# A change to a kernel

A Trainium2 kernel in Tile for eight cores. Each change is traced through the code before it is run; then its result is given, and at the end why.

## The inputs

From the reference program:

~~~python
kernel_name = 'mk_vit_tower_cls_d1_tok_img512_r4_8c1fb7'
~~~

The reference program's inputs, by name, type and shape, before any split over the cores:

~~~text
x: bfloat16 [32, 1, 128, 128]
cls_tok: bfloat16 [1, 1, 128]
L0_tok_W1_w: bfloat16 [128, 256]
L0_tok_W1_b: bfloat16 [128]
L0_tok_W1_sw: bfloat16 [128, 256]
L0_tok_W1_sb: bfloat16 [128]
L0_tok_W2_w: bfloat16 [128, 256]
L0_tok_W2_b: bfloat16 [128]
L0_tok_W2_sw: bfloat16 [128, 256]
L0_tok_W2_sb: bfloat16 [128]
L0_tok_W3_w: bfloat16 [128, 128]
L0_tok_W3_b: bfloat16 [128]
L0_tok_eps_in1: bfloat16 [256]
L0_tok_eps_out1: bfloat16 [128]
L0_tok_eps_in2: bfloat16 [256]
L0_tok_eps_out2: bfloat16 [128]
L0_attn_Wq: bfloat16 [128, 128]
L0_attn_bq: bfloat16 [128]
L0_attn_Wk: bfloat16 [128, 128]
L0_attn_bk: bfloat16 [128]
L0_attn_Wv: bfloat16 [128, 128]
L0_attn_bv: bfloat16 [128]
L0_attn_Wo: bfloat16 [128, 128]
L0_attn_bo: bfloat16 [128]
L0_attn_rel_k: bfloat16 [137, 16]
L0_attn_rel_v: bfloat16 [137, 16]
L0_ffn_Wr: bfloat16 [8, 128]
L0_ffn_br: bfloat16 [8]
L0_ffn_W1: bfloat16 [8, 128, 256]
L0_ffn_b1: bfloat16 [8, 256]
L0_ffn_W2: bfloat16 [8, 256, 128]
L0_ffn_b2: bfloat16 [8, 128]
~~~

## The kernel

This version passes the check below.

~~~python
import math
import ml_dtypes
import numpy as np
from concourse import bass, mybir
from concourse.libnrt import (
    PhysicalAddress,
    get_dma_mask_from_physical,
    logical_to_physical_core_id,
)
BF = mybir.dt.bfloat16
F32 = mybir.dt.float32
AF = mybir.ActivationFunctionType
OP = mybir.AluOpType
AX = mybir.AxisListType
B = 4
T = 65
N = B * T
H = 8
GS = (16, 16, 16, 12, 5)
G0 = (0, 16, 32, 48, 60)
QG = 16
NG = 5
SCALE = 1.0 / math.sqrt(128.0)
SAFE = 60.0
def input_shard_spec():
    return {"x": (("core_a", "core_b", "hbm"), None, None, None)}
def _np_consts():
    ident = np.eye(128)
    cen = np.eye(128) - 1.0 / 128
    mean = np.full((128, 128), 1.0 / 128)
    oneq = np.zeros((128, 4, 128))
    for j in range(4):
        oneq[:, j, 32 * j : 32 * j + 32] = 1
    hm = np.zeros((128, H, QG))
    for h in range(H):
        hm[h * 16 : h * 16 + 16, h] = 1.0
    par = np.zeros((128, 2))
    for p in range(128):
        par[p, (p // 16) % 2] = 1.0
    pos = np.arange(64, dtype=np.float32)[:, None]
    div = np.exp(np.arange(0, 128, 2, dtype=np.float32) * (-math.log(10000.0) / 128))
    ang = pos * div
    pe = np.stack([np.sin(ang), np.cos(ang)], axis=-1).reshape(64, 128)
    pet = np.concatenate([np.zeros((128, 1)), pe.T], axis=1)
    petl = pet - pet.astype(ml_dtypes.bfloat16).astype(np.float64)
    parts = [("ident", ident), ("cen", cen), ("mean", mean), ("pet", pet), ("petl", petl), ("par", par),
             ("oneq", oneq.reshape(128, 512)), ("hm", hm.reshape(128, H * QG))]
    cols, o = {}, 0
    for n, p in parts:
        cols[n] = (o, o + p.shape[1])
        o += p.shape[1]
    c = np.concatenate([p for _, p in parts], axis=1)
    return np.ascontiguousarray(c.astype(ml_dtypes.bfloat16)), cols
def _bc(ap, dim, n):
    a = [list(d) for d in ap.ap]
    a.insert(dim, [0, n])
    return bass.AP(ap.tensor, ap.offset, a)
def _dram(t, offset, dims):
    ap = t[:] if not isinstance(t, bass.AP) else t
    return bass.AP(ap.tensor, ap.offset + offset, [list(d) for d in dims])
def kernel(tc, ins, outs):
    nc = tc.nc
    I = {k.replace("L0_", ""): v for k, v in ins.items()}
    cst_np, ccol = _np_consts()
    cst_d = nc.inline_tensor(cst_np, name="cst_d")
    nck = cst_np.shape[1]
    out = outs[0]
    def flat(name):
        a = I[name]
        return a[tuple(slice(None) for _ in a.shape)]
    with (
        tc.sbuf_pool(name="sb", bufs=1) as sb,
        tc.sbuf_pool(name="rot", bufs=3) as rot,
        tc.psum_pool(name="psa", bufs=1) as psa,
        tc.psum_pool(name="ps", bufs=6) as psp,
        nc.allow_non_contiguous_dma(reason="small vectors as columns"),
    ):
        def psum(shape, name, dt=F32):
            return psp.tile(shape, dt, tag="ps", name=name)
        def t(shape, name, dt=BF):
            return sb.tile(shape, dt, name=name)
        every = t([T, 8, 512], "every")
        cst = t([128, nck], "cst")
        epc = t([128, 6], "epc")
        bsc = t([128, 4], "bsc")
        w1, w2, s1, s2 = (t([128, 256], n) for n in ("w1", "w2", "s1", "s2"))
        w3 = t([128, 128], "w3")
        xr = t([32, 2048], "xr")
        tokc = t([128, 2], "tokc")
        qkc = t([128, 4], "qkc")
        b1c = t([128, 8, 2], "b1c")
        wq, wk, wv, wo = (t([128, 128], n) for n in ("wq", "wk", "wv", "wo"))
        rk = t([65, 2, 16], "rk")
        rv = t([65, 65, 16], "rv")
        wrt = t([128, 8], "wrt")
        brr = t([T, 8], "brr")
        f1 = t([128, 8, 128, 2], "f1")
        f2 = t([128, 8, 2, 128], "f2")
        b2r = t([128, 128], "b2r")
        NP = 3 * T + 128
        hns = [t([128, NP], f"hn{i}") for i in range(2)]
        kT = t([128, NP], "kT")
        u = t([128, B, T], "u")
        comb = t([T, 160], "comb")
        rkt = t([128, 192], "rkt")
        eps5 = t([128, 1], "eps5", F32)
        tiny = t([128, 1], "tiny", F32)
        rvr = t([65, 65, H, 16], "rvr")
        def col(name, r=1):
            return _dram(flat(name), 0, [[1, 128], [128, r]])
        c0 = ccol["par"][1]
        sy, ac, gp = nc.sync, nc.scalar, nc.gpsimd
        PEE, ACE, DVE = mybir.EngineType.PE, mybir.EngineType.Activation, mybir.EngineType.DVE
        order = tc.manual_schedule(engines={PEE, ACE, DVE, mybir.EngineType.Pool})
        order.__enter__()
        wz = t([128, 512], "wz")
        nc.vector.memset(wz[:], 0.0)
        nc.vector.memset(b2r[:], 0.0)
        sy.dma_start(out=epc[:, 4:5], in_=col("tok_eps_out1"))
        ac.dma_start(out=epc[:, 5:6], in_=col("tok_eps_out2"))
        gp.dma_start(out=epc[:, 0:2], in_=col("tok_eps_in1", 2))
        ac.dma_start(out=epc[:, 2:4], in_=col("tok_eps_in2", 2))
        sy.dma_start(out=xr[:], in_=_dram(I["x"][:, :, :, :], 0, [[2048, 32], [1, 2048]]))
        sy.dma_start(out=cst[:, 0:c0], in_=cst_d[:, 0:c0])
        sy.dma_start(out=w1[:], in_=flat("tok_W1_w"))
        sy.dma_start(out=s1[:], in_=flat("tok_W1_sw"))
        sy.dma_start(out=w2[:], in_=flat("tok_W2_w"))
        sy.dma_start(out=s2[:], in_=flat("tok_W2_sw"))
        gp.dma_start(out=tokc[:, 0:1], in_=col("tok_W3_b"))
        gp.dma_start(out=tokc[:, 1:2], in_=_dram(I["cls_tok"][:, :, :], 0, [[1, 128], [1, 1]]))
        gp.dma_start(out=bsc[:, 0:1], in_=col("tok_W1_b"))
        gp.dma_start(out=bsc[:, 1:2], in_=col("tok_W1_sb"))
        gp.dma_start(out=bsc[:, 2:3], in_=col("tok_W2_b"))
        gp.dma_start(out=bsc[:, 3:4], in_=col("tok_W2_sb"))
        sy.dma_start(out=w3[:], in_=flat("tok_W3_w"))
        sy.dma_start(out=rk[:], in_=_dram(flat("attn_rel_k"), 64, [[16, 65], [65 * 16, 2], [1, 16]]))
        sy.dma_start(out=rv[:], in_=_dram(flat("attn_rel_v"), 64, [[16, 65], [16, 65], [1, 16]]))
        sy.dma_start(out=wq[:], in_=flat("attn_Wq"))
        sy.dma_start(out=wk[:], in_=flat("attn_Wk"))
        gp.dma_start(out=qkc[:, 0:1], in_=col("attn_bq"))
        sy.dma_start(out=cst[:, c0:nck], in_=cst_d[:, c0:nck])
        sy.dma_start(out=wv[:], in_=flat("attn_Wv"))
        sy.dma_start(out=wo[:], in_=flat("attn_Wo"))
        sy.dma_start(out=qkc[:, 2:3], in_=col("attn_bv"))
        sy.dma_start(out=qkc[:, 3:4], in_=col("attn_bo"))
        sy.dma_start(out=wrt[:], in_=_dram(flat("ffn_Wr"), 0, [[1, 128], [128, 8]]))
        sy.dma_start(out=brr[:], in_=_dram(flat("ffn_br"), 0, [[0, T], [1, 8]]))
        sy.dma_start(out=b1c[:], in_=_dram(flat("ffn_b1"), 0, [[2, 128], [256, 8], [1, 2]]))
        sy.dma_start(out=f1[:], in_=_dram(flat("ffn_W1"), 0, [[256, 128], [32768, 8], [1, 256]]))
        sy.dma_start(out=f2[:], in_=_dram(flat("ffn_W2"), 0, [[256, 128], [32768, 8], [1, 256]]))
        sy.dma_start(out=b2r[0:8, :], in_=flat("ffn_b2"))
        cc_ = lambda n: cst[:, ccol[n][0] : ccol[n][1]]
        ident, cen, mean, pet, petl = (cc_(n) for n in ("ident", "cen", "mean", "pet", "petl"))
        oneq = cc_("oneq").rearrange("p (j m) -> p j m", j=4)
        hm = cc_("hm").rearrange("p (h q) -> p h q", h=H)
        mm = nc.tensor.matmul
        ts = nc.vector.tensor_scalar
        tt = nc.vector.tensor_tensor
        stt = nc.vector.scalar_tensor_tensor
        act = nc.scalar.activation
        vcopy = nc.vector.tensor_copy
        def acc(o_, l_, r_, start=False, stop=False):
            mm(o_, l_, r_, start=start, stop=stop, skip_group_check=True)
        def warm(n, width=512):
            wp = psum([128, 512], nc.get_next_instruction_name().replace("-", "_"))
            for _ in range(n):
                mm(wp[:, 0:width], wz[:, 0:128], wz[:, 0:width], start=True, stop=True)
        warm(8)
        nc.scalar.preload_act_table_set("natural_log_exp_and_others")
        nc.vector.memset(eps5[:], 1e-5)
        nc.vector.memset(tiny[:], 1e-36)
        for z in (*hns, kT):
            nc.vector.memset(z[:, N:NP], 0.0)
        nc.vector.memset(rkt[:, 130:192], 0.0)
        sq = t([128, NP], "sq")
        ych = t([128, 2, NP], "ych")
        nc.vector.memset(sq[:, N:NP], 0.0)
        nc.vector.memset(ych[:, :, N:NP], 0.0)
        nc.vector.memset(u[:, :, 0:1], 0.0)
        nc.vector.memset(comb[:, 32:160], 0.0)
        ax = t([128, 6], "ax", F32)
        tt(out=ax[:], in0=epc[:], in1=epc[:], op=OP.mult)
        act(out=ax[:], in_=ax[:], func=AF.Ln, bias=tiny[:, 0:1])
        act(out=ax[:], in_=ax[:], func=AF.Exp, scale=-0.25)
        nc.scalar.preload_act_table(AF.Mish)
        xw = t([32, 8, 16, 16], "xw")
        fx = t([128, 6], "fx", F32)
        bn = t([128, 2], "bn", F32)
        diag = [t([128, 128], f"diag{i}") for i in range(2)]
        wn = [t([128, 2, 128], f"wn{i}") for i in range(2)]
        xT = t([128, 2, 256], "xT")
        vcopy(out=xw[:], in_=xr[:].rearrange("p (py wx px) -> p wx py px", wx=8, px=16))
        tt(out=fx[:], in0=ax[:], in1=epc[:], op=OP.mult)
        for i in range(2):
            ts(out=diag[i][:], in0=ident, scalar1=fx[:, 4 + i : 5 + i], scalar2=None, op0=OP.mult)
        xp = psum([128, 2, 8, 32], "xp", BF)
        for c in range(2):
            for wx in range(8):
                nc.tensor.transpose(
                    xp[:, c, wx, :], xw[:, wx, 8 * c : 8 * c + 8, :].rearrange("p a b -> p (a b)"),
                    ident[0:32, 0:32])
        tws = []
        for i, (w, s) in enumerate(((w1, s1), (w2, s2))):
            t1 = psum([128, 2, 128], f"t1_{i}")
            t2 = psum([128, 2, 128], f"t2_{i}")
            for c in range(2):
                mm(t1[:, c, :], w[:, c * 128 : c * 128 + 128], ident, start=c == 0, stop=c == 1)
            for c in range(2):
                mm(t2[:, c, :], s[:, c * 128 : c * 128 + 128], diag[i][:], start=c == 0, stop=c == 1)
            wt = t([128, 2, 128], f"wt{i}")
            nc.scalar.copy(out=wt[:], in_=t1[:])
            tws.append((wt, t2))
        vcopy(out=xT[:].rearrange("p c (bh wx) -> p c bh wx", wx=8), in_=xp[:].rearrange("p c wx bh -> p c bh wx"))
        w3t = t([128, 2, 128], "w3t")
        w3p = psum([128, 2, 128], "w3p")
        mm(w3p[:, 0, :], w3[:], cen, start=True, stop=False)
        mm(w3p[:, 1, :], w3[:], ident, start=False, stop=True)
        nc.scalar.copy(out=w3t[:], in_=w3p[:])
        def scaled(i):
            for c in range(2):
                stt(out=wn[i][:, c, :], in0=tws[i][1][:, c, :], scalar=fx[:, 2 * i + c : 2 * i + c + 1],
                    in1=tws[i][0][:, c, :], op0=OP.mult, op1=OP.add)
            stt(out=bn[:, i : i + 1], in0=bsc[:, 2 * i + 1 : 2 * i + 2], scalar=fx[:, 4 + i : 5 + i],
                in1=bsc[:, 2 * i : 2 * i + 1], op0=OP.mult, op1=OP.add)
        scaled(0)
        scaled(1)
        tokf = t([128, 2], "tokf", F32)
        gp.tensor_copy(out=tokf[:], in_=tokc[:])
        base = t([128, T], "base", F32)
        gp.tensor_scalar(out=base[:], in0=pet, scalar1=tokf[:, 0:1], scalar2=None, op0=OP.add)
        gp.tensor_tensor(out=base[:], in0=base[:], in1=petl, op=OP.add)
        gp.tensor_copy(out=base[:, 0:1], in_=tokf[:, 1:2])
        bases = [t([128, T], f"base{i}") for i in range(2)]
        gp.tensor_copy(out=bases[0][:], in_=base[:])
        gp.tensor_tensor(out=bases[1][:], in0=base[:], in1=bases[0][:], op=OP.subtract)
        rkr = t([65, 2, H, 16], "rkr")
        gp.tensor_copy(out=rkr[:], in_=_bc(rk[:], 2, H))
        for a0, a1 in ((49, 65),):
            gp.tensor_copy(out=rvr[:, a0:a1], in_=_bc(rv[:, a0:a1, :], 2, H))
        ycw = psa.tile([128, 512], F32, name="yc")
        yc = ycw[:, 0:N]
        yfw = psa.tile([128, 512], F32, name="yf")
        yf = yfw[:, 0:N]
        ycv = yc.rearrange("p (b t) -> p b t", b=B)
        yfv = yf.rearrange("p (b t) -> p b t", b=B)
        def idle(n, width=252):
            for _ in range(n):
                acc(yfw[:, N : N + width], wz[:, 0:128], wz[:, 0:width])
        gps = psum([128, 256], "gps")
        ips = psum([128, 256], "ips")
        for c in range(2):
            mm(gps[:], wn[0][:, c, :], xT[:, c, :], start=c == 0, stop=c == 1)
        for c in range(2):
            mm(ips[:], wn[1][:, c, :], xT[:, c, :], start=c == 0, stop=c == 1)
        for i in range(2):
            acc(ycv, cen, _bc(bases[i][:], 1, B), start=i == 0)
            acc(yfv, ident, _bc(bases[i][:], 1, B), start=i == 0)
        idle(2)
        gate = t([128, 256], "gate", F32)
        act(out=gate[:], in_=gps[:], func=AF.Mish, bias=bn[:, 0:1])
        nc.scalar.preload_act_table_set("natural_log_exp_and_others")
        stt(out=u[:, :, 1:T], in0=ips[:].rearrange("p (b l) -> p b l", b=B), scalar=bn[:, 1:2],
            in1=gate[:].rearrange("p (b l) -> p b l", b=B), op0=OP.add, op1=OP.mult)
        uf = u[:].rearrange("p b t -> p (b t)")
        acc(yc, w3t[:, 0, :], uf, stop=True)
        acc(yf, w3t[:, 1, :], uf)
        rkp = psum([128, 2, 65], "rkp")
        for i in range(2):
            mm(rkp[:, i, :], rkr[:, i].rearrange("p h d -> p (h d)"), ident[0:65, 0:65], start=i == 0, stop=i == 1)
        qkf = t([128, 4], "qkf", F32)
        parf = t([128, 2], "parf", F32)
        b1f = t([128, 16], "b1f", F32)
        wos = t([128, 1], "wos", F32)
        wop = t([128, 2, 2, 128], "wop")
        bof = t([128, 2], "bof", F32)
        bob = t([128, 1], "bob")
        ycb = t([128, N], "ycb")
        amax = t([128, 3], "amax", F32)
        qp = psum([128, N], "qp")
        kp = psum([128, N], "kp")
        sq0 = t([128, N], "sq0")
        lnv = t([128, N], "lnv", F32)
        rs0 = t([128, N], "rs0", F32)
        act(out=sq0[:], in_=yc, func=AF.Square)
        vp0 = psum([128, N], "var0")
        mm(vp0[:], mean, sq0[:], start=True, stop=True)
        vcopy(out=ycb[:], in_=yc)
        act(out=lnv[:], in_=vp0[:], func=AF.Ln, bias=eps5[:, 0:1])
        mm(qp[:], wq[:], ycb[:], start=True, stop=True)
        mm(kp[:], wk[:], ycb[:], start=True, stop=True)
        act(out=rs0[:], in_=lnv[:], func=AF.Exp, scale=-0.5)
        nc.scalar.copy(out=rkt[:, 0:130].rearrange("p (a b) -> p a b", a=2), in_=rkp[:])
        vcopy(out=qkf[:, 0:1], in_=qkc[:, 0:1])
        kpc = t([128, N], "kpc", F32)
        vcopy(out=kpc[:], in_=kp[:])
        idle(11)
        qn = t([128, N], "qn", F32)
        qb = t([128, B, T], "qb")
        qbf = qb[:].rearrange("p b t -> p (b t)")
        tt(out=qn[:], in0=qp[:], in1=rs0[:], op=OP.mult)
        ts(out=qbf, in0=qn[:], scalar1=qkf[:, 0:1], scalar2=None, op0=OP.add)
        gp.tensor_tensor(out=kT[:, 0:N], in0=kpc[:], in1=rs0[:], op=OP.mult)
        hn = hns[0]
        gp.tensor_tensor(out=hn[:, 0:N], in0=ycb[:], in1=rs0[:], op=OP.mult)
        for a0, a1 in ((33, 49), (17, 33), (5, 17), (0, 5)):
            gp.tensor_copy(out=rvr[:, a0:a1], in_=_bc(rv[:, a0:a1, :], 2, H))
        gp.memset(every[0:1, 0, 0:2], 0.0)
        qms, sps = [], []
        def mkq(g):
            n, q0 = GS[g], G0[g]
            qm = t([128, B, H, n], f"qm{g}")
            tt(out=qm[:], in0=_bc(qb[:, :, q0 : q0 + n], 2, H), in1=_bc(hm[:, :, 0:n], 1, B), op=OP.mult)
            qms.append(qm)
        mkq(0)
        mkq(1)
        nc.vector.tensor_reduce(out=amax[:, 2:3], in_=rkt[:, 0:130], axis=AX.X, op=OP.max, apply_absolute_value=True)
        for i, a in enumerate((qbf, kT[:, 0:N])):
            nc.vector.tensor_reduce(out=amax[:, i : i + 1], in_=a, axis=AX.X, op=OP.max, apply_absolute_value=True)
        bnd = t([128, 1], "bnd")
        stt(out=bnd[:], in0=amax[:, 1:2], scalar=amax[:, 2:3], in1=amax[:, 0:1], op0=OP.add, op1=OP.mult)
        for g in range(2, NG):
            mkq(g)
        v = t([T, B, 128], "v")
        for g in range(NG):
            t0, n = G0[g], GS[g]
            if g == 2:
                bp = psum([128, H], "bp")
                mm(bp[:], _bc(bnd[:], 1, 128)[:, :, 0], hm[:, :, 0], start=True, stop=True)
                top_b = t([1, 1], "top_b", F32)
                nc.vector.tensor_reduce(out=top_b[:], in_=bp[0:1], axis=AX.X, op=OP.max)
                flag = t([1, 1], "flag", mybir.dt.int32)
                ts(out=flag[:], in0=top_b[:], scalar1=SAFE / SCALE, scalar2=None, op0=OP.is_gt)
            qm = qms[g]
            if g == 2:
                vp = psum([128, B, 128], "vp")
                for b in range(B):
                    acc(vp[:, b, :], hn[:, b * T : b * T + 128], wv[:], start=b == 0, stop=b == B - 1)
            sp = psum([128, B, H, n], f"s{g}")
            for b in range(B):
                acc(sp[:, b], kT[:, b * T : b * T + 128], qm[:, b], start=b == 0)
            spv = sp[:].rearrange("p b h q -> p (b h) q")
            qmv = qm[:].rearrange("p b h q -> p (b h) q")
            for j in range(n):
                tk = t0 + j
                acc(spv[:, :, j], rkt[:, 64 - tk : 192 - tk], qmv[:, :, j], stop=j == n - 1)
            sps.append(sp)
        unsafe = nc.vector.value_load(flag[0:1, 0:1], min_val=0, max_val=1)
        F = B * H * QG
        with tc.If(unsafe == 1):
            sc = t([96, NG, F], "sc", F32)
            sx = t([96, NG * F], "sx", F32)
            mx = t([96, NG * F // 32], "mx", F32)
            mq = t([32, NG * F // 32], "mq", F32)
            nc.vector.memset(sc[:], -3e38)
            for g in range(NG):
                vcopy(out=sc[0:T, g, 0 : B * H * GS[g]], in_=sps[g][0:T].rearrange("p b h q -> p (b h q)"))
            nc.vector.transpose(out=sx[:], in_=sc[:].rearrange("p g f -> p (g f)"))
            nc.vector.reduce_max(out=mx[:], in_=sx[:].rearrange("p (k c) -> p k c", c=32), axis=AX.X)
            for q in (32, 64):
                vcopy(out=mq[:], in_=mx[q : q + 32])
                tt(out=mx[0:32], in0=mx[0:32], in1=mq[:], op=OP.max)
            vcopy(out=sx[0:32].rearrange("p (k c) -> p k c", c=32), in_=_bc(mx[0:32], 2, 32))
            mb = t([96, NG, F], "mb", F32)
            nc.vector.transpose(out=mb[0:32].rearrange("p g f -> p (g f)"), in_=sx[0:32])
            for q in (32, 64):
                vcopy(out=mb[q : q + 32], in_=mb[0:32])
            for g in range(NG):
                tt(out=sps[g][0:T].rearrange("p b h q -> p (b h q)"), in0=sc[0:T, g, 0 : B * H * GS[g]],
                   in1=mb[0:T, g, 0 : B * H * GS[g]], op=OP.subtract)
        vcopy(out=parf[:], in_=cc_("par"))
        vcopy(out=b1f[:], in_=b1c[:].rearrange("p e c -> p (e c)"))
        nc.vector.reduce_sum(out=wos[:], in_=wo[:], axis=AX.X)
        ts(out=wos[:], in0=wos[:], scalar1=-1.0 / 128, scalar2=None, op0=OP.mult)
        for p in range(2):
            ts(out=wop[:, 0, p, :], in0=wo[:], scalar1=wos[:, 0:1], scalar2=parf[:, p : p + 1],
               op0=OP.add, op1=OP.mult)
            ts(out=wop[:, 1, p, :], in0=wo[:], scalar1=parf[:, p : p + 1], scalar2=None, op0=OP.mult)
        vcopy(out=v[:], in_=vp[0:T])
        vcopy(out=qkf[:, 2:4], in_=qkc[:, 2:4])
        xs = t([128, 2, B, T], "xs")
        prs = [t([T, B, H, GS[g]], f"p{g}") for g in range(NG)]
        sus, rcs = [], []
        def expo(g):
            act(out=prs[g][:], in_=sps[g][0:T], func=AF.Exp, scale=SCALE)
        def sums(g):
            su = psum([128, B, 2, GS[g]], f"su{g}")
            prv = prs[g][:].rearrange("p b (j hh) q -> p j b hh q", hh=2)
            for j in range(4):
                acc(su[:], oneq[0:T, j], prv[:, j], start=j == 0, stop=j == 3)
            lr = rot.tile([128, B, 2, QG], F32, tag="lr", name=f"lr{g}")[:, :, :, 0 : GS[g]]
            act(out=lr, in_=su[:], func=AF.Ln)
            rc = rot.tile([128, B, 2, QG], F32, tag="rc", name=f"rc{g}")[:, :, :, 0 : GS[g]]
            act(out=rc, in_=lr, func=AF.Exp, scale=-1.0)
            rcs.append(rc)
        def project(g):
            q_ = slice(G0[g], G0[g] + GS[g])
            for k, y_ in ((0, ycv), (1, yfv)):
                for p in range(2):
                    acc(y_[:, :, q_], wop[:, k, p, :], xs[:, p, :, q_], stop=k == 0 and p == 1 and g == NG - 1)
        for g in range(3):
            expo(g)
        sums(0)
        for g in range(NG):
            t0, n, pr = G0[g], GS[g], prs[g]
            if g + 3 < NG:
                expo(g + 3)
            if g + 1 < NG:
                sums(g + 1)
            xx = psum([128, B, H, n], f"x{g}")
            for b in range(B):
                acc(xx[:, b], v[:, b, :], pr[:, b], start=b == 0)
            xxv = xx[:].rearrange("p b h q -> p (b h) q")
            prq = pr[:].rearrange("p b h q -> p (b h) q")
            for j in range(n):
                acc(xxv[:, :, j], rvr[:, 64 - t0 - j].rearrange("p h d -> p (h d)"), prq[:, :, j],
                    stop=j == n - 1)
            if g > 0:
                project(g - 1)
            rc = rcs[g]
            put = lambda q_: xs[q_, :, :, t0 : t0 + n].rearrange("p hh b q -> p b hh q")
            nd = 4
            if g in (1, 3):
                nd = 3
                xq = rot.tile([128, B, 2, QG], BF, tag="xq", name=f"xq{g}")
                q_ = slice(96, 128)
                nc.scalar.copy(out=xq[q_, :, :, 0:n], in_=xx[q_, :, 6:8, :])
                nc.gpsimd.tensor_tensor(out=put(q_), in0=xq[q_, :, :, 0:n], in1=rc[q_], op=OP.mult)
            for j in range(nd):
                q_ = slice(32 * j, 32 * j + 32)
                tt(out=put(q_), in0=xx[q_, :, 2 * j : 2 * j + 2, :], in1=rc[q_], op=OP.mult)
            if g == 1:
                bop = psum([128, 2], "bop")
                acc(bop[:, 0:1], wo[:], qkc[:, 2:3], start=True)
                tt(out=bof[:, 0:1], in0=bop[:, 0:1], in1=qkf[:, 3:4], op=OP.add)
                vcopy(out=bob[:], in_=bof[:, 0:1])
            if g == 2:
                acc(bop[:, 1:2], cen, bob[:], stop=True)
                vcopy(out=bof[:, 1:2], in_=bop[:, 1:2])
        idle(5)
        project(NG - 1)
        idle(4)
        act(out=sq[:, 0:N], in_=yc, func=AF.Square, bias=bof[:, 1:2])
        ts(out=ych[:, 0, 0:N], in0=yc, scalar1=bof[:, 1:2], scalar2=None, op0=OP.add)
        stt(out=ych[:, 1, 0:N], in0=yc, scalar=bof[:, 1:2], in1=ych[:, 0, 0:N], op0=OP.add, op1=OP.subtract)
        vp = psum([128, N], "var1")
        mm(vp[:], mean, sq[:, 0:N], start=True, stop=True)
        rp = psum([128, B, 9], "rp")
        for b in range(B):
            acc(rp[:, b, 8:9], sq[:, b * T : b * T + 128], mean[:, 0:1], start=b == 0)
        idle(5)
        act(out=lnv[:], in_=vp[:], func=AF.Ln, bias=eps5[:, 0:1])
        rst = t([T, B, 1], "rst", F32)
        act(out=rst[:], in_=rp[0:T, :, 8:9], func=AF.Ln, bias=eps5[0:T, 0:1])
        rs = t([128, N], "rs", F32)
        act(out=rs[:], in_=lnv[:], func=AF.Exp, scale=-0.5)
        act(out=rst[:], in_=rst[:], func=AF.Exp, scale=-0.5)
        nc.scalar.preload_act_table_set("gelu_and_others")
        for i in range(2):
            for b in range(B):
                acc(rp[:, b, 0:8], ych[:, i, b * T : b * T + 128], wrt[:], stop=i == 1 and b == 3)
        idle(4)
        xf = hns[1]
        stt(out=xf[:, 0:N], in0=yc, scalar=bof[:, 1:2], in1=rs[:], op0=OP.add, op1=OP.mult)
        lg = t([T, B, 8], "lg", F32)
        tt(out=lg[:], in0=rp[0:T, :, 0:8], in1=rst[:].to_broadcast([T, B, 8]), op=OP.mult)
        tt(out=lg[:], in0=lg[:], in1=_bc(brr[:], 1, B), op=OP.add)
        top = t([T, B, 8], "top", F32)
        for b in range(B):
            nc.vector.max(out=top[:, b, :], in_=lg[:, b, :])
        bc8 = lambda a: a.to_broadcast([T, B, 8])
        ex = t([T, B, 8], "ex", F32)
        tt(out=ex[:], in0=lg[:], in1=bc8(top[:, :, 0:1]), op=OP.subtract)
        msk = t([T, B, 8], "msk", F32)
        tt(out=msk[:], in0=lg[:], in1=bc8(top[:, :, 1:2]), op=OP.is_ge)
        ges = {}
        def up(e, mid=None):
            ge = t([128, 2, N], f"ge{e}")
            for c in range(2):
                hp = psum([128, N], f"h{e}_{c}")
                mm(hp[:], f1[:, e, :, c], xf[:, 0:N], start=True, stop=True)
                act(out=ge[:, c, :], in_=hp[:], func=AF.Gelu, bias=b1f[:, 2 * e + c : 2 * e + c + 1])
                if mid is not None and c == 0:
                    mid()
            ges[e] = ge
        def up_tanh():
            act(out=th[:], in_=ex[:], func=AF.Tanh, scale=0.5)
        th = t([T, B, 8], "th", F32)
        up(0, up_tanh)
        de = t([T, B, 8], "de", F32)
        ts(out=de[:], in0=th[:], scalar1=-1.0, scalar2=1.0, op0=OP.mult, op1=OP.add)
        nc.vector.reciprocal(out=de[:], in_=de[:])
        stt(out=ex[:], in0=th[:], scalar=1.0, in1=de[:], op0=OP.add, op1=OP.mult)
        es = t([T, B, 1], "es", F32)
        nc.vector.reduce_sum(out=es[:, :, 0], in_=ex[:], axis=AX.X)
        tt(out=ex[:], in0=ex[:], in1=msk[:], op=OP.mult)
        nc.vector.reciprocal(out=es[:], in_=es[:])
        cv = comb[:, 0:32].rearrange("p (b e) -> p b e", b=B)
        tt(out=cv, in0=ex[:], in1=bc8(es[:]), op=OP.mult)
        gws = {}
        def gate_of(e):
            cb = psum([128, N], f"cb{e}")
            for b in range(B):
                acc(cb[:, b * T : b * T + T], _bc(comb[:, b * 8 + e : b * 8 + e + 1], 1, 128)[:, :, 0],
                    ident[0:T, 0:T], start=b == 0, stop=b == 3)
            return cb
        def gated(e):
            cb = gate_of(e)
            gw = t([128, 2, N], f"gw{e}")
            if e in (2, 4):
                cbs = t([128, N], f"cbs{e}")
                nc.scalar.copy(out=cbs[:], in_=cb[:])
                gp.tensor_tensor(out=gw[:], in0=_bc(cbs[:], 1, 2), in1=ges[e][:], op=OP.mult)
            elif e < 7:
                tt(out=gw[:], in0=_bc(cb[:], 1, 2), in1=ges[e][:], op=OP.mult)
            else:
                for c in range(2):
                    tt(out=gw[:, c, :], in0=cb[:], in1=ges[e][:, c, :], op=OP.mult)
            gws[e] = gw
        NCM = 5
        yt = [ycw[0:T, 0:256].rearrange("p (j d) -> p j d", j=2)]
        def down(e):
            gw = gws[e]
            for c in range(2):
                if e < NCM:
                    acc(yf, f2[:, e, c, :], gw[:, c, :])
                else:
                    for j in range(4):
                        acc(yt[j // 2][:, j % 2, :], gw[:, c, j::4], f2[:, e, c, :],
                            start=e == NCM and c == 0 and j % 2 == 0, stop=e == 7 and c == 1 and j % 2 == 1)
        def start_yo():
            for j in range(4):
                acc(yt[j // 2][:, j % 2, :], yo[:, j::4], ident)
        for e in (1, 2, 3):
            up(e)
        idle(8)
        cp = psum([128, B, T], "cp")
        combT = t([128, B, T], "combT")
        gated(0)
        gated(2)
        gated(1)
        up(4)
        idle(2)
        gated(3)
        down(0)
        up(5)
        gated(4)
        for b in range(B):
            acc(cp[:, b, :], comb[:, b * 8 : b * 8 + 128], ident[0:T, 0:T], start=b == 0, stop=b == 3)
        vcopy(out=combT[:], in_=cp[:])
        down(1)
        up(6)
        gated(5)
        down(2)
        acc(yfv, b2r[:], combT[:])
        down(3)
        up(7)
        gated(6)
        down(4)
        yo = t([128, N], "yo")
        act(out=yo[:], in_=yf, func=AF.Identity, bias=bof[:, 0:1])
        gated(7)
        yt.append(psum([T, 2, 128], "yt1"))
        down(5)
        start_yo()
        down(6)
        down(7)
        mine = t([T, 4, 128], "mine")
        vcopy(out=mine[:, 0:2], in_=yt[0])
        nc.scalar.copy(out=mine[:, 2:4], in_=yt[1][:])
        order.__exit__(None, None, None)
        with tc.collective(replica_groups=[list(range(8))], shared_outs=[every[:]], sems=1) as cc:
            (recv,) = cc.sems
            for arm in tc.SwitchCoreId([mybir.EngineType.Pool, mybir.EngineType.SP], n=512):
                lg_id = arm.logical
                rank = lg_id % 8
                dst = logical_to_physical_core_id(lg_id - rank, arm.node_id_4, trn_type="TRN2")
                pa = PhysicalAddress.from_phys(dst)
                mask = get_dma_mask_from_physical(arm.pa.phys, dst)
                cc.remote_dma(
                    every[:, rank, :], mine[:].rearrange("p j d -> p (j d)"), remote_sem=recv,
                    pid=pa.pnc, routing_id=pa.rid, dma_engine_mask=mask)
                if rank == 0:
                    tot = 0
                    for r in range(8):
                        sp_ = logical_to_physical_core_id(lg_id + r, arm.node_id_4, trn_type="TRN2")
                        tot += bin(get_dma_mask_from_physical(sp_, dst)).count("1")
                    cc.wait_inc(recv, tot, acquire=[every[:]])
                    nc.sync.dma_start(
                        out=out[:, :, :].flatten().rearrange("(r p f) -> p r f", r=8, p=T), in_=every[:])
~~~

## The check

Each version is built for the chip and then run in the instruction-level simulator with its race detector on. The run must end, and the outputs must be finite and agree with the reference within bounds. A version can fail by a data race, a semaphore race, a deadlock, NaN or inf, wrong values, a read of memory that it has not written, or a refusal by the build. The simulator fills memory that was never written with NaN and refuses most reads of bytes that still belong to an earlier tile. Tile gives a tile its slot at its first write; tiles of one tag take their slots in the order in which the code first writes them, while other ready work may be reordered; a deadlock over slots is found when the kernel is built.

## Change 1, to the kernel above

~~~diff
--- before.py
+++ after.py
@@ -290,9 +290,24 @@
         mm(kp[:], wk[:], ycb[:], start=True, stop=True)
         act(out=rs0[:], in_=lnv[:], func=AF.Exp, scale=-0.5)
         nc.scalar.copy(out=rkt[:, 0:130].rearrange("p (a b) -> p a b", a=2), in_=rkp[:])
-        vcopy(out=qkf[:, 0:1], in_=qkc[:, 0:1])
+        vcopy(out=qkf[:], in_=qkc[:])
+        nc.vector.tensor_reduce(out=amax[:, 2:3], in_=rkp[:].rearrange("p a b -> p (a b)"), axis=AX.X, op=OP.max,
+                                apply_absolute_value=True)
+        nc.vector.reduce_sum(out=wos[:], in_=wo[:], axis=AX.X)
         kpc = t([128, N], "kpc", F32)
         vcopy(out=kpc[:], in_=kp[:])
+        side = ycw[:, N : N + 16]
+        acc(side[:, 0:1], wo[:], qkc[:, 2:3])
+        woc = t([128, 128], "woc")
+        nc.scalar.copy(out=parf[:], in_=cc_("par"))
+        nc.scalar.mul(wos[:], wos[:], -1.0 / 128)
+        act(out=woc[:], in_=wo[:], func=AF.Identity, bias=wos[:, 0:1])
+        act(out=bof[:, 0:1], in_=side[:, 0:1], func=AF.Identity, bias=qkf[:, 3:4])
+        nc.scalar.copy(out=bob[:], in_=bof[:, 0:1])
+        for p in range(2):
+            act(out=wop[:, 0, p, :], in_=woc[:], func=AF.Copy, scale=parf[:, p : p + 1])
+            act(out=wop[:, 1, p, :], in_=wo[:], func=AF.Copy, scale=parf[:, p : p + 1])
+        nc.scalar.copy(out=b1f[:], in_=b1c[:].rearrange("p e c -> p (e c)"))
         idle(11)
         qn = t([128, N], "qn", F32)
         qb = t([128, B, T], "qb")
@@ -311,30 +326,15 @@
             qm = t([128, B, H, n], f"qm{g}")
             tt(out=qm[:], in0=_bc(qb[:, :, q0 : q0 + n], 2, H), in1=_bc(hm[:, :, 0:n], 1, B), op=OP.mult)
             qms.append(qm)
-        mkq(0)
-        mkq(1)
-        nc.vector.tensor_reduce(out=amax[:, 2:3], in_=rkt[:, 0:130], axis=AX.X, op=OP.max, apply_absolute_value=True)
-        for i, a in enumerate((qbf, kT[:, 0:N])):
-            nc.vector.tensor_reduce(out=amax[:, i : i + 1], in_=a, axis=AX.X, op=OP.max, apply_absolute_value=True)
-        bnd = t([128, 1], "bnd")
-        stt(out=bnd[:], in0=amax[:, 1:2], scalar=amax[:, 2:3], in1=amax[:, 0:1], op0=OP.add, op1=OP.mult)
-        for g in range(2, NG):
-            mkq(g)
         v = t([T, B, 128], "v")
-        for g in range(NG):
+        def scores(g):
             t0, n = G0[g], GS[g]
-            if g == 2:
-                bp = psum([128, H], "bp")
-                mm(bp[:], _bc(bnd[:], 1, 128)[:, :, 0], hm[:, :, 0], start=True, stop=True)
-                top_b = t([1, 1], "top_b", F32)
-                nc.vector.tensor_reduce(out=top_b[:], in_=bp[0:1], axis=AX.X, op=OP.max)
-                flag = t([1, 1], "flag", mybir.dt.int32)
-                ts(out=flag[:], in0=top_b[:], scalar1=SAFE / SCALE, scalar2=None, op0=OP.is_gt)
             qm = qms[g]
             if g == 2:
                 vp = psum([128, B, 128], "vp")
                 for b in range(B):
                     acc(vp[:, b, :], hn[:, b * T : b * T + 128], wv[:], start=b == 0, stop=b == B - 1)
+                nc.scalar.copy(out=v[:], in_=vp[0:T])
             sp = psum([128, B, H, n], f"s{g}")
             for b in range(B):
                 acc(sp[:, b], kT[:, b * T : b * T + 128], qm[:, b], start=b == 0)
@@ -344,7 +344,26 @@
                 tk = t0 + j
                 acc(spv[:, :, j], rkt[:, 64 - tk : 192 - tk], qmv[:, :, j], stop=j == n - 1)
             sps.append(sp)
+        mkq(0)
+        scores(0)
+        acc(side[:, 1:2], cen, bob[:])
+        nc.scalar.copy(out=bof[:, 1:2], in_=side[:, 1:2])
+        for i, a in enumerate((qbf, kT[:, 0:N])):
+            nc.vector.tensor_reduce(out=amax[:, i : i + 1], in_=a, axis=AX.X, op=OP.max, apply_absolute_value=True)
+        bnd = t([128, 1], "bnd")
+        stt(out=bnd[:], in0=amax[:, 1:2], scalar=amax[:, 2:3], in1=amax[:, 0:1], op0=OP.add, op1=OP.mult)
+        idle(2)
+        acc(side[:, 8:16], _bc(bnd[:], 1, 128)[:, :, 0], hm[:, :, 0])
+        mkq(1)
+        top_b = t([1, 1], "top_b", F32)
+        nc.vector.tensor_reduce(out=top_b[:], in_=side[0:1, 8:16], axis=AX.X, op=OP.max)
+        flag = t([1, 1], "flag", mybir.dt.int32)
+        ts(out=flag[:], in0=top_b[:], scalar1=SAFE / SCALE, scalar2=None, op0=OP.is_gt)
         unsafe = nc.vector.value_load(flag[0:1, 0:1], min_val=0, max_val=1)
+        for g in range(2, NG):
+            mkq(g)
+        for g in range(1, NG):
+            scores(g)
         F = B * H * QG
         with tc.If(unsafe == 1):
             sc = t([96, NG, F], "sc", F32)
@@ -367,16 +386,6 @@
             for g in range(NG):
                 tt(out=sps[g][0:T].rearrange("p b h q -> p (b h q)"), in0=sc[0:T, g, 0 : B * H * GS[g]],
                    in1=mb[0:T, g, 0 : B * H * GS[g]], op=OP.subtract)
-        vcopy(out=parf[:], in_=cc_("par"))
-        vcopy(out=b1f[:], in_=b1c[:].rearrange("p e c -> p (e c)"))
-        nc.vector.reduce_sum(out=wos[:], in_=wo[:], axis=AX.X)
-        ts(out=wos[:], in0=wos[:], scalar1=-1.0 / 128, scalar2=None, op0=OP.mult)
-        for p in range(2):
-            ts(out=wop[:, 0, p, :], in0=wo[:], scalar1=wos[:, 0:1], scalar2=parf[:, p : p + 1],
-               op0=OP.add, op1=OP.mult)
-            ts(out=wop[:, 1, p, :], in0=wo[:], scalar1=parf[:, p : p + 1], scalar2=None, op0=OP.mult)
-        vcopy(out=v[:], in_=vp[0:T])
-        vcopy(out=qkf[:, 2:4], in_=qkc[:, 2:4])
         xs = t([128, 2, B, T], "xs")
         prs = [t([T, B, H, GS[g]], f"p{g}") for g in range(NG)]
         sus, rcs = [], []
@@ -397,13 +406,11 @@
             for k, y_ in ((0, ycv), (1, yfv)):
                 for p in range(2):
                     acc(y_[:, :, q_], wop[:, k, p, :], xs[:, p, :, q_], stop=k == 0 and p == 1 and g == NG - 1)
-        for g in range(3):
+        for g in range(NG):
             expo(g)
         sums(0)
         for g in range(NG):
             t0, n, pr = G0[g], GS[g], prs[g]
-            if g + 3 < NG:
-                expo(g + 3)
             if g + 1 < NG:
                 sums(g + 1)
             xx = psum([128, B, H, n], f"x{g}")
@@ -414,8 +421,8 @@
             for j in range(n):
                 acc(xxv[:, :, j], rvr[:, 64 - t0 - j].rearrange("p h d -> p (h d)"), prq[:, :, j],
                     stop=j == n - 1)
-            if g > 0:
-                project(g - 1)
+            if g > 1:
+                project(g - 2)
             rc = rcs[g]
             put = lambda q_: xs[q_, :, :, t0 : t0 + n].rearrange("p hh b q -> p b hh q")
             nd = 4
@@ -428,15 +435,8 @@
             for j in range(nd):
                 q_ = slice(32 * j, 32 * j + 32)
                 tt(out=put(q_), in0=xx[q_, :, 2 * j : 2 * j + 2, :], in1=rc[q_], op=OP.mult)
-            if g == 1:
-                bop = psum([128, 2], "bop")
-                acc(bop[:, 0:1], wo[:], qkc[:, 2:3], start=True)
-                tt(out=bof[:, 0:1], in0=bop[:, 0:1], in1=qkf[:, 3:4], op=OP.add)
-                vcopy(out=bob[:], in_=bof[:, 0:1])
-            if g == 2:
-                acc(bop[:, 1:2], cen, bob[:], stop=True)
-                vcopy(out=bof[:, 1:2], in_=bop[:, 1:2])
-        idle(5)
+        idle(4)
+        project(NG - 2)
         project(NG - 1)
         idle(4)
         act(out=sq[:, 0:N], in_=yc, func=AF.Square, bias=bof[:, 1:2])
@@ -506,7 +506,7 @@
         def gated(e):
             cb = gate_of(e)
             gw = t([128, 2, N], f"gw{e}")
-            if e in (2, 4):
+            if e == 2:
                 cbs = t([128, N], f"cbs{e}")
                 nc.scalar.copy(out=cbs[:], in_=cb[:])
                 gp.tensor_tensor(out=gw[:], in0=_bc(cbs[:], 1, 2), in1=ges[e][:], op=OP.mult)
@@ -516,7 +516,7 @@
                 for c in range(2):
                     tt(out=gw[:, c, :], in0=cb[:], in1=ges[e][:, c, :], op=OP.mult)
             gws[e] = gw
-        NCM = 5
+        NCM = 6
         yt = [ycw[0:T, 0:256].rearrange("p (j d) -> p j d", j=2)]
         def down(e):
             gw = gws[e]
@@ -539,30 +539,29 @@
         gated(2)
         gated(1)
         up(4)
-        idle(2)
         gated(3)
         down(0)
         up(5)
-        gated(4)
         for b in range(B):
             acc(cp[:, b, :], comb[:, b * 8 : b * 8 + 128], ident[0:T, 0:T], start=b == 0, stop=b == 3)
         vcopy(out=combT[:], in_=cp[:])
         down(1)
         up(6)
-        gated(5)
+        gated(4)
+        down(3)
+        up(7)
         down(2)
         acc(yfv, b2r[:], combT[:])
-        down(3)
-        up(7)
+        gated(5)
+        down(4)
         gated(6)
-        down(4)
+        down(5)
         yo = t([128, N], "yo")
         act(out=yo[:], in_=yf, func=AF.Identity, bias=bof[:, 0:1])
         gated(7)
         yt.append(psum([T, 2, 128], "yt1"))
-        down(5)
+        down(6)
         start_yo()
-        down(6)
         down(7)
         mine = t([T, 4, 128], "mine")
         vcopy(out=mine[:, 0:2], in_=yt[0])
~~~

### Trace

1. The hunks, in order.
 - Hunk 1: `vcopy(out=qkf[:], in_=qkc[:])` replaces a one-column copy. `amax[:, 2:3]` is now reduced from PSUM `rkp`. `wos`, `parf`, `wop`, `bof`, `bob` and `b1f` move up, mostly to ScalarE, and `woc` is new. `side = ycw[:, N : N + 16]` is new, in the `yc` bank.
 - Hunks 2 and 3: the score loop becomes `scores(g)`; `v` is copied by ScalarE; `bp` and its tag "ps" tile go, replaced by `side[:, 8:16]`. `value_load` moves ahead of scores 1 to 4.
 - Hunk 4: the old preparation block after the If goes, including `vcopy(out=qkf[:, 2:4], in_=qkc[:, 2:4])`.
 - Hunks 5 to 7: all five `expo` calls come first; `project` lags by two; the `bop` tile goes.
 - Hunks 8 to 10: only gate 2 goes through Pool; `NCM = 6`; the tail is reordered.

2. `side` and the accumulate bits. N = 260, so `side` is columns 260 to 275 of a 512-column bank. Could `acc(side[:, 0:1], ...)`, with start False, add onto stale data? `acc(ycv, cen, ..., start=i == 0)` issued `first_mm` for that bank earlier on the same queue. The Trainium skill (PSUM) states that this clears the bits of the whole 2 KiB bank over the written quadrants, and M = 128 covers all four. No later matmul wrote columns 260 and up of `ycw`, since `idle` targets `yfw`. The columns 0, 1 and 8 to 15 are each written once, so each overwrites. No `start` occurs in that bank again until `down` at e = 6. The `side` values therefore hold.

3. Bank sharing between engines. ScalarE reads `side[:, 0:1]`, VectorE reads `side[0:1, 8:16]`, and PE writes the same bank. These are accesses to one tensor, `ycw`, whose same-bank pairs on two engines Tile orders with semaphores. This closes the collision question.

4. `qkf` and `qkc`. The changed line is `vcopy(out=qkf[:], in_=qkc[:])`, with `qkc = t([128, 4], "qkc")`, so columns 0, 1, 2 and 3 are read. The writers of `qkc` under that name are three.
 - `gp.dma_start(out=qkc[:, 0:1], in_=col("attn_bq"))` writes column 0.
 - `sy.dma_start(out=qkc[:, 2:3], in_=col("attn_bv"))` writes column 2.
 - `sy.dma_start(out=qkc[:, 3:4], in_=col("attn_bo"))` writes column 3.
 Does anything write column 1? `col` defaults to r = 1, so the first DMA is one column wide. The memsets cover `wz`, `b2r`, `eps5`, `tiny`, the tails of `hns` and `kT`, `rkt`, `sq`, `ych`, `u`, `comb` and `every`; `qkc` is not among them. The pool "sb" has bufs=1 and `qkc` has its own tag, so no earlier tile fills those bytes through this name. The earlier code copied 0:1 and 2:4 separately, which skipped column 1. The copy now reads 128 partitions of two bytes that nobody wrote.

5. Does the value matter downstream? Uses of `qkf` are `[:, 0:1]` in the `qbf` tensor_scalar and `[:, 3:4]` as bias of `bof`. Column 1 of `qkf` goes nowhere, so no output becomes NaN through it. The check, however, lists a read of unwritten memory as a failure by itself, and the read is unconditional on VectorE.

6. Moved preparation operands. `parf` reads `cc_("par")`, which ends at `c0`, inside the first cst DMA. `wos` is reduced on VectorE, then scaled in place by ScalarE, then used as the bias for `woc`. `woc` in bf16 times a parity of 0 or 1 gives what the former add-and-multiply gave. Identity and Copy are cheap functions present in every table set, so no wrong table is active. `b1c` arrives by an SP DMA that waits on none of this work. Nothing unwritten is read here.

7. Tag "ps" with six slots. At the If the live tiles are s0, s1, s2, s3 and s4; `vp` is first written between s1 and s2, giving six at most. `qp`, `kp`, `var0` and `rkp` all have their last readers earlier: `qn`, `kpc`, `lnv`, and the copy and reduce of `rkp`. `su0` needs a slot after `vp` was copied to `v` by ScalarE in `scores(2)` and after the five `expo` calls. PE reaches `sums(0)` only after all the scores, and ScalarE's `expo` calls precede its `Ln` of `su0`. No cycle appears.

8. Queue crossing. ScalarE's copy of `side[:, 1:2]` waits for a PE matmul on `bob`, which ScalarE wrote earlier. `bnd` on VectorE needs `qbf`, `kT` from Pool and `amax[:, 2:3]`, all issued earlier. `flag` then needs the bound matmul, which precedes `scores(1)` on PE. The chain runs forwards.

9. The projection trips. Loop g = 2, 3, 4 calls project(0), (1), (2); then project(3) and project(4) follow. All five run once, and stop falls on g = 4.

10. The tail. `down(0)` to `down(5)` now add into `yf`: order 0, 1, 3, 2, 4, 5, each after its `gated`. The `yo` read follows `down(5)`. `down(6)`, with e == NCM, starts both yt tiles at c = 0 and even j; `start_yo` then adds, and `down(7)` stops. `combT` is ready before the `b2r` matmul. The sums are complete.

11. Weighing. One fault stands: column 1 of `qkc` is read by the widened copy although nothing has written it. It is certain on every schedule and comes before the scores. NaN travels only into the dead `qkf[:, 1]`, so naming it as NaN on the way is the second possibility. The forecast is a refusal of the read of unwritten memory.

Verdict before the run: it reads memory that it has not written, or goes out of bounds (chance of passing: 6 in 100).

### Result

The version read memory that it had not written, or went out of bounds.

~~~text
concourse.bass_interp.WorkerFailure: Worker process crashed during simulation: 1 (exit code 1), 2 (exit code 1), 3 (exit code 1), 4 (exit code 1), 5 (exit code 1), 6 (exit code 1), 7 (exit code 1), 8 (exit code 1)
Worker 1 raised RuntimeError: Attempt to read data for sbuf tensor qkc_117 (id: 17) accessed memory that's partially uninitialized
(The other workers' errors are in this exception's `raised`, and on stderr.)
~~~

## Trying a fix

Step 4 found this fault: the refused read of `qkc_117` is `vcopy(out=qkf[:], in_=qkc[:])` taking column 1, which none of the three DMAs fills. A repair has to read only columns 0, 2 and 3. Splitting the copy at its new, early place keeps the hoisted bias ready for `bof`.

~~~diff
--- before.py
+++ after.py
@@ -291,5 +291,6 @@
         act(out=rs0[:], in_=lnv[:], func=AF.Exp, scale=-0.5)
         nc.scalar.copy(out=rkt[:, 0:130].rearrange("p (a b) -> p a b", a=2), in_=rkp[:])
-        vcopy(out=qkf[:], in_=qkc[:])
+        vcopy(out=qkf[:, 0:1], in_=qkc[:, 0:1])
+        vcopy(out=qkf[:, 2:4], in_=qkc[:, 2:4])
         nc.vector.tensor_reduce(out=amax[:, 2:3], in_=rkp[:].rearrange("p a b -> p (a b)"), axis=AX.X, op=OP.max,
                                 apply_absolute_value=True)
~~~

Both copies read only columns that DMAs write, and `qkf[:, 1]` has no reader, so the refusal goes. The patch adds one VectorE instruction and no tile, so slot counts stay. The simulation stopped early, so the `side` accumulations, the moved ScalarE work and the reordered tail may hide a second fault. Recounting the written bits, the six slots and the starts with `NCM = 6` shows none, which makes a pass likely. Chance of passing: 90 in 100.

The patched version passed the check.

The run confirms that the unwritten column was the fault and shows no second one in the simulator; the patched version was not run on a chip. The patch cures the fault and gives up only the single copy, for one more VectorE instruction. "A repair has to read only columns 0, 2 and 3" is too strict: a memset of `qkc` before its DMAs would also do. Column 2 of `qkf` has no reader, so `3:4` would suffice.

## Why change 1 failed

The rule comes from the check: a VectorE copy's read of SBUF bytes that were never written is refused, even where nothing uses the value. The kernel before the change was protected by its two slices, 0:1 and 2:4, which skip column 1.

By the code, only the checker objects: `qkf` is read at 0:1 and 3:4 alone, so on a chip (not run) stale bytes would go to a column that nothing uses.

The trace in hindsight. Step 4 decided it, by listing the writers column by column. Step 5 rightly saw that the value is dead, and step 11 rightly ranked the read as certain on every schedule.

One list is incomplete: step 4 says "The memsets cover" and leaves out `sc`, which `nc.vector.memset(sc[:], -3e38)` fills inside the If; this does not touch `qkc`. Recounted and right: column offset N = 260, six tag "ps" tiles at most, and the `down` order 0, 1, 3, 2, 4, 5. The doubts about `side`, the slots and the tail are settled for the simulator by the patched version, which keeps those lines and passes.

To carry over. When separate column copies are merged into one copy of a whole tile, check that every column of the source has a writer, including a column whose value nothing uses.
